# A change to a kernel

A Trainium2 kernel in raw Bass. Each change is traced through the code before it is run; then its result is given, and at the end why.

## The inputs

The reference program's inputs, by name, type and shape:

~~~text
x: float32 [3125, 128]
src: int32 [103125]
dst: int32 [103125]
edge_attr_32: float32 [103125, 32]
L0_gnn_Wq: float32 [256, 128]
L0_gnn_bq: float32 [256]
L0_gnn_Wk: float32 [256, 128]
L0_gnn_bk: float32 [256]
L0_gnn_Wv: float32 [256, 128]
L0_gnn_bv: float32 [256]
L0_gnn_We: float32 [256, 32]
L0_gnn_Wskip: float32 [128, 128]
L0_gnn_bskip: float32 [128]
L0_gnn_ln1_g: float32 [128]
L0_gnn_ln1_b: float32 [128]
L0_gnn_W1: float32 [256, 128]
L0_gnn_b1: float32 [256]
L0_gnn_W2: float32 [128, 256]
L0_gnn_b2: float32 [128]
L0_gnn_ln2_g: float32 [128]
L0_gnn_ln2_b: float32 [128]
L1_gnn_W0: float32 [128, 256]
L1_gnn_as0: float32 [4, 64]
L1_gnn_ad0: float32 [4, 64]
L1_gnn_b0: float32 [256]
L1_gnn_W1: float32 [256, 256]
L1_gnn_as1: float32 [4, 64]
L1_gnn_ad1: float32 [4, 64]
L1_gnn_b1: float32 [256]
L1_gnn_W2: float32 [256, 128]
L1_gnn_as2: float32 [4, 32]
L1_gnn_ad2: float32 [4, 32]
L1_gnn_b2: float32 [128]
L2_gnn_base_w_src: float32 [128, 128]
L2_gnn_spline_w_src: float32 [128, 128, 11]
L2_gnn_base_w_dst: float32 [128, 128]
L2_gnn_spline_w_dst: float32 [128, 128, 11]
L2_gnn_double_attn: float32 [1, 4, 32]
L2_gnn_bias: float32 [128]
L2_gnn_prelu_a: float32 []
L3_gnn_Wq: float32 [4, 128, 32]
L3_gnn_Wk: float32 [4, 128, 32]
L3_gnn_Wv: float32 [4, 128, 32]
~~~

## The kernel

This version passes the check below. Parts that the changes do not touch are left out, as marked.

~~~python
from contextlib import ExitStack
import numpy as np
import concourse.bass as bass
from concourse import mybir
F32 = mybir.dt.float32
I32 = mybir.dt.int32
BF16 = mybir.dt.bfloat16
ALU = mybir.AluOpType
ACT = mybir.ActivationFunctionType
X = mybir.AxisListType.X
P = 128
N = 3125
E = 103125
# ... lines 14 to 18 left out
NG = NB // G
NEG = -1e30
LOW = -1e38
NEG_SLOPE = 0.2
GE = 2 * P
CT = 24
GC = CT // 2
NGR = (E + NB * (GE - 1)) // GE
SIZES = [GC] * 34 + [7, 6, 6]
NCH = len(SIZES)
# ... lines 29 to 36 stand in the diff
OWN_AT = NCH % RING * CT
SLOTS = RING * GC
HALO = GE + 2
EPAIRS = E + 1 + GE + 2
ROW = CT + 2
assert BASE[NCH] == NGR and QN >= -(-NGR // RG) * RG and SHORT == list(range(FULL, NCH)) and SIZES == sorted(SIZES)[::-1]
assert NB % G == 0
class Ctx:
    def __init__(self, nc):
# ... lines 46 to 49 left out
    def sb(self, name, shape, dt=F32, stack=None):
        return (stack or self.keep).enter_context(self.nc.sbuf_tensor(name, shape, dt))
    def dram(self, name, shape, dt=F32):
        return self.nc.dram_tensor(name, shape, dt, kind="Internal").ap()
# ... lines 54 to 64 left out
    def sb(self, name, shape, dt=F32):
        return self.stack.enter_context(self.nc.sbuf_tensor(f"{self.name}_{name}", shape, dt))
# ... lines 67 to 76 left out
class Chain:
    def __init__(self, eng, sem, steps=None):
        self.eng, self.sem, self.steps, self.k, self.base, self.first = eng, sem, steps, 0, 0, steps is None
        self.fixed = steps is not None
# ... lines 81 to 103 left out
def behind(eng, sem, value):
    if not (isinstance(value, int) and value <= 0):
        eng.wait_ge(sem, value)
def bcast(ap, shape, axis):
    return ap.unsqueeze(axis).to_broadcast(shape)
def prepare(c, T, x_in, heads_in, dst_rows, pairs, W, table):
    nc = c.nc
    ph = Phase(c, "prep")
# ... lines 112 to 121 left out
    before = ph.sb("before", [NB, 1])
# ... lines 123 to 129 left out
    S = ph.sb("S", [P, NB + 1])
# ... lines 131 to 162 left out
    with nc.Block() as block:
        @block.gpsimd
        def _(g):
            g.iota(i_col[:], [[P, 1]], base=0, channel_multiplier=1).then_inc(s("iotas"), 1)
            g.iota(i_blk[:], [[P, 1]], base=0, channel_multiplier=P).then_inc(s("iotas"), 1)
            g.iota(i_row[:], [[1, P]], base=0, channel_multiplier=0).then_inc(s("iotas"), 1)
            g.iota(i_grp[:], [[P, QK]], base=0, channel_multiplier=1).then_inc(s("iotas"), 1)
# ... lines 170 to 184 left out
        def _(sp):
# ... lines 186 to 194 left out
            rows = d_pen.rearrange("(k q u) e -> u q k e", k=QK, u=2)
            for u in range(2):
                sp.dma_start(rows[u], penf[:, :, u * P:u * P + P + 1]).then_inc(s("pen_out"), 16)
# ... lines 198 to 201 left out
            for h in range(4):
                sp.dma_start(T.pen[h * ROW:h * ROW + CT, 0:FULL, :],
                             d_pen[0:FULL * CT, :].rearrange("(c t) e -> t c e", t=CT)).then_inc(s("pen_in"), 16)
                for k in SHORT:
                    sp.dma_start(T.pen[h * ROW:h * ROW + 2 * SIZES[k], k, :],
                                 d_pen[2 * BASE[k]:2 * BASE[k + 1], :]).then_inc(s("pen_in"), 16)
# ... lines 208 to 214 left out
        def _(pe):
# ... lines 216 to 232 left out
            pe.matmul(pt[:, 5, 0:NCH], T.ones[:], firsts[:, 0, :], start=True, stop=True).then_inc(s("firsts_ps"), 1)
            pe.wait_ge(s("firsts"), 2)
            pe.matmul(pt[:, 6, 0:NCH], T.ones[:], firsts[:, 1, :], start=True, stop=True).then_inc(s("firsts_ps"), 1)
# ... lines 236 to 238 left out
        def _(v):
# ... lines 240 to 288 left out
            v.nop(nofuse=True).then_inc(s("meta"), 1)
# ... lines 290 to 299 left out
            v.tensor_copy(srcf[:], gp[:, :, 1:GE + 1, 0]).then_inc(s("srcf"), 1)
            ch.link(v.tensor_tensor(newf[:], dstf[:, :, 1:GE + 2], dstf[:, :, 0:GE + 1], ALU.not_equal))
            v.tensor_scalar(penf[:], newf[:], LOW, None, ALU.mult).then_inc(s("penf"), 1)
            v.tensor_scalar(later, newf[:, :, 0:GE], 0.0, NEG, ALU.is_equal, ALU.mult).then_inc(s("later"), 1)
# ... lines 304 to 308 left out
            for n, tab in enumerate((T.rel, T.src, T.flag)):
# ... lines 310 to 314 left out
            for k in SHORT:
                v.tensor_copy(firsts[:, 0, k:k + 1], T.rel[0:1, 2 * BASE[k]:2 * BASE[k] + 1])
            v.tensor_copy(firsts[:, 0, 0:FULL], T.rel[0:1, 0:FULL * CT].rearrange("p (c t) -> p c t", t=CT)[:, :, 0]
# ... lines 318 to 321 left out
            for k in SHORT:
                v.tensor_copy(firsts[:, 1, k:k + 1], meta_row[:, BASE[k]:BASE[k] + 1, 0])
            v.tensor_copy(firsts[:, 1, 0:FULL], meta_row[:, 0:BASE[FULL], 0].rearrange("p (c g) -> p c g", g=GC)[:, :, 0]
                          ).then_inc(s("firsts"), 1)
            for d in range(2):
                at = 1 - d
                whole = meta_row[:, 0:BASE[FULL], 2 + 2 * d:4 + 2 * d].rearrange("p (c g) o -> p c g o", g=GC)
                v.tensor_copy(T.pent[:, 0:FULL, d, at:CT + at].rearrange("p c (g u) -> p c g u", u=2), whole)
                for k in SHORT:
                    n = 2 * SIZES[k]
                    v.tensor_copy(T.pent[:, k, d, at:n + at].rearrange("p (g u) -> p g u", u=2),
                                  meta_row[:, BASE[k]:BASE[k + 1], 2 + 2 * d:4 + 2 * d])
                    v.memset(T.pent[:, k, d, n + at:CT + at], 0.0)
            v.wait_ge(s("firsts_ps"), 2)
            v.tensor_copy(T.first[:], pt[:, 6, 0:NCH])
            v.tensor_scalar(T.chosen[:], pt[:, 5, 0:NCH], T.pid[:], None, ALU.is_equal).then_inc(s("chosen"), 1)
# ... lines 338 to 342 left out
                node_in.scalar(a, i)
            a.wait_ge(s("h_out"), 16 * NG)
    ph.close()
def message_pass(c, T, name, kind, H, C, W, F, table, nd, acc, attr=None, att=None, ring=None, own_to=None):
    nc = c.nc
    ph = Phase(c, name)
    s = ph.sem
    gat, conv, dot, gatv2 = [kind == k for k in ("gat", "conv", "dot", "gatv2")]
# ... lines 351 to 361 stand in the diff
    shrink = ph.sb("shrink", [P, H])
# ... lines 363 to 370 stand in the diff
        inval = ph.sb("inval", [P, CT])
        top1 = ph.sb("top1", [P, 1])
        most = ph.sb("most", [1, 4])
        delta = ph.sb("delta", [1, 2])
    else:
        low = ph.sb("low", [P, HT])
        shrink_log = ph.sb("shrink_log", [P, H])
        fwd, bwd, whole = [ph.sb(n, [HT, P]) for n in ("fwd", "bwd", "whole")]
# ... lines 379 to 387 left out
    if gat:
# ... lines 389 to 392 left out
        low_own = ph.sb("low_own", [P, HT])
    if not gatv2:
        p_sb = ph.sb("p_sb", [P, RING, HT])
    if dot:
        spare = T.flag[:]
        prod = spare[:, 0:4 * P].rearrange("p (b u f) -> p b u f", b=2, u=2)
        raw = spare[:, 4 * P:4 * P + HT]
    if conv:
# ... lines 401 to 406 stand in the diff
    with nc.Block() as block:
        @block.gpsimd
        def _(gp):
            for ch in range(NCH):
                r = ch % RING
                gp.wait_ge(s("ix"), ch + 1)
                for g in range(SIZES[ch]):
                    if ch >= RING:
                        gp.wait_ge(s("scat"), BASE[ch - RING] + g + 1)
                    gp.nop(nofuse=True)
                    for u in range(2):
                        t = 2 * g + u
                        width = P if conv else W
                        gp.indirect_dma_start(out=ring[:, r, t, 0:width], out_offset=None, in_=table[:, :],
                                              in_offset=bass.IndirectOffsetOnAxis(ap=ixb[:, r, t:t + 1], axis=0)
                                              ).then_inc(s(f"got{r * GC + g}"), 16)
        @block.sync
        def _(sp):
            def landed(ch):
                for g in range(SIZES[ch]):
# ... lines 427 to 433 stand in the diff
            def attributes(ch, r, g):
                n = BASE[ch] + g
                first = sp.value_load(T.e0[0:1, bass.ds(n, 1)], min_val=0, max_val=E)
                if ch >= RING:
                    sp.wait_ge(s("scat"), BASE[ch - RING] + g + 1)
# ... lines 439 to 457 stand in the diff
                for i in range(NG):
                    sp.wait_ge(s("scat"), BASE[NCH - RING + ((i + 1) * G - 1) // CT + 1])
                    own_rows(i, kept[:, OWN_AT:])
# ... lines 461 to 468 stand in the diff
        @block.vector
        def _(v):
# ... lines 471 to 480 stand in the diff
                    v.wait_ge(s(f"got{r * GC + g}"), 32 * use + 32)
                    v.wait_ge(s(f"attr_in{r * GC + g}"), 16 * use + 16)
                    behind(v, s("logits"), 2 * n)
                    for u in range(2):
                        t = 2 * g + u
                        v.wait_ge(s("ex"), 2 * n + u + 1)
                        for h in range(H):
                            last = v.scalar_tensor_tensor(junk[:, u, h, :], ring[:, r, t, :], 1.0,
                                                          ex_ps[:, 2 * (n % 2) + u, h * W:(h + 1) * W], ALU.mult, ALU.mult,
                                                          accum_out=lg[:, r, h * ROW + t:h * ROW + t + 1])
                        last.then_inc(s("logits"), 1)
                if dot:
                    val = prod[:, n % 2]
                    if at == 0:
                        v.wait_ge(s(f"got{r * GC + g}"), 32 * use + 32)
                        v.wait_ge(s("ex"), n + 1)
                        behind(v, s("logits"), n - 1)
                        v.nop(nofuse=True)
                        v.tensor_tensor(val, ring[:, r, 2 * g:2 * g + 2, 0:P],
                                        ex_ps[:, n % EXB, 0:2 * P].rearrange("p (u f) -> p u f", u=2), ALU.mult
                                        ).then_inc(s("prod"), 1)
                    if at == 1:
                        if g == 0:
                            behind(v, s("by_v"), i)
# ... lines 505 to 507 left out
                if gatv2:
                    val = z[:, n % 2].rearrange("p u (h c) -> p u h c", h=H)
                    if at == 0:
                        v.wait_ge(s(f"got{r * GC + g}"), 32 * use + 32)
                        v.wait_ge(s("ex"), n + 1)
                        behind(v, s("logits"), n - 1)
                        v.nop(nofuse=True)
                        v.tensor_tensor(z[:, n % 2], ring[:, r, 2 * g:2 * g + 2, :],
                                        ex_ps[:, n % EXB, 0:2 * F].rearrange("p (u f) -> p u f", u=2), ALU.add
                                        ).then_inc(s("z"), 1)
                    if at == 1:
# ... lines 519 to 522 left out
                    if at == 2:
                        if g == 0:
                            behind(v, s("by_v"), i)
# ... lines 526 to 528 left out
            def messages(i, r, g):
                if conv:
                    return
                if g == 0:
                    v.wait_ge(s("p"), (2 if gat else 1) * (i + 1))
                rows = ring[:, r, 2 * g:2 * g + 2, :]
                if gatv2:
                    rows = rows.rearrange("p u (h c) -> p u h c", h=H)
# ... lines 537 to 543 left out
            def add(i, g):
                m = BASE[i] + g
                block_of = v.value_load(T.blk[0:1, bass.ds(m, 1)], min_val=0, max_val=NB - 1)
                v.wait_ge(s("scat"), m + 1)
                v.nop(nofuse=True)
                v.wait_ge(s("added"), m + SCB)
                here = acc[:, bass.ds(block_of, 1), :].rearrange("p o f -> p (o f)")
                v.tensor_tensor(here, here, sc_ps[:, m % SCB, 0:F], ALU.add).then_inc(s("added"), 1)
            def shrink_sums(ch):
# ... lines 553 to 555 left out
                v.wait_ge(s("added"), BASE[ch] + SCB)
# ... lines 557 to 559 left out
                else:
                    here = acc[:, bass.ds(block_of, 1), :].rearrange("p o (h c) -> p (o h) c", h=H)
                    v.tensor_tensor(here, here, bcast(shrink[:], [P, H, F // H], 2), ALU.mult).then_inc(s("shrunk"), 1)
                v.wait_ge(s("shrunk"), ch + 1)
            def node_maxima(ch, r, at):
# ... lines 565 to 567 left out
                if at == -1:
                    mc.begin(ch)
                    if ct < CT:
                        for of in [leaky[:], own[:]] if gat else []:
                            v.memset(by_head(of)[:, :, ct:CT], LOW)
                        v.memset(by_head(lg[:, r if conv else 0, :])[:, :, ct:CT], LOW).then_inc(s("short"), 1)
                        v.wait_ge(s("short"), ch - FULL + 1)
                    if gat:
                        v.wait_ge(s("chunk_in"), ch + 1)
                        v.wait_ge(s("ex"), BASE[ch + 1])
# ... lines 578 to 593 left out
                    if dot:
                        v.wait_ge(s("logits"), BASE[ch + 1])
# ... lines 596 to 620 left out
                if at == 7:
                    v.wait_ge(s("whole_T"), ch + 1)
                    v.nop(nofuse=True)
                    maxima = mx_ps[:, WHOLE:WHOLE + HT]
                    if gat:
# ... lines 626 to 629 left out
                if at == 9:
                    v.wait_ge(s("delta_all"), ch + 1)
                    v.nop(nofuse=True)
                    coming = lg[0:1, (r + 1) % RING if conv else 0, :]
                    v.tensor_copy(by_head(coming)[:, :, CT + 1], by_head(runs[:, 0, 0:HT])[:, :, CT])
                    v.tensor_scalar(shrink_log[:], mx_ps[:, DELTA:DELTA + H], 0.0, T.chosen[:, bass.ds(ch, 1)],
                                    ALU.min, ALU.mult).then_inc(s("shrink_log"), 1)
            def all_maximum(ch, at):
                if at == -1:
                    mc.begin(ch)
                    ct = 2 * SIZES[ch]
                    mc.link(v.tensor_scalar(inval[:, 0:ct], T.rel[:, bass.ds(2 * BASE[ch], ct)], P - 0.5, NEG,
                                            ALU.is_gt, ALU.mult))
                    v.wait_ge(s("logits"), BASE[ch + 1])
                    behind(v, s("p"), ch)
                    v.nop(nofuse=True)
# ... lines 646 to 649 left out
                if at == 1:
# ... lines 651 to 656 left out
                if at == 3:
                    v.wait_ge(s("delta_all"), ch + 1)
                    v.nop(nofuse=True)
                    v.tensor_copy(T.level[:, ch, :], mx_ps[:, P:P + 2]).then_inc(s("low"), 1)
            def step(i, r, use, reads, maxima, sums_, before):
                part = lambda at: all_maximum(i - 1, at) if gatv2 else node_maxima(i - 1, (r - 1) % RING, at)
                read = SIZES[i] if reads else 0
                summed = SIZES[i - 2] if sums_ else 0
                if conv and sums_:
                    one_hot(i - 2, 0)
                if maxima:
                    part(-1)
# ... lines 669 to 674 stand in the diff
                        messages(i - 2, (r + 1) % RING, g)
                    if g < read:
                        logits(i, r, g, use, 1)
                    if g < 2 and before:
                        add(i - 3, SIZES[i - 3] - 2 + g)
                    if 2 <= g < summed:
                        add(i - 2, g - 2)
                    if g < read:
# ... lines 683 to 685 left out
                    if g == 1 and sums_:
                        shrink_sums(i - 2)
            if gat:
# ... lines 689 to 692 left out
            v.memset(acc, 0.0).then_inc(s("added"), SCB)
            if conv:
# ... lines 695 to 699 left out
            v.wait_ge(s("blank"), 1)
            steps(v, step)
            add(NCH - 1, SIZES[NCH - 1] - 2)
            add(NCH - 1, SIZES[NCH - 1] - 1)
            v.wait_ge(s("added"), NGR + SCB)
        @block.tensor
        def _(pe):
            def expand(i, r, g, use):
# ... lines 708 to 744 stand in the diff
                    if conv:
                        pe.wait_ge(s("logits"), 2 * BASE[ch + 1])
                        if ch >= FULL:
                            pe.wait_ge(s("short"), ch - FULL + 1)
                    else:
                        pe.wait_ge(s("by_v"), ch + 1)
                    behind(pe, s("shrink_log"), ch)
                    pe.nop(nofuse=True)
                    pe.transpose(mx_ps[0:HT, V_T:V_T + P], lg[:, r if conv else 0, :], T.ident[:]).then_inc(s("v_T"), 1)
                if at == 2:
                    pe.wait_ge(s("ends"), 2 * ch + 2)
                    pe.nop(nofuse=True)
                    pe.transpose(row_of(0), fwd[:, P - 1:P], T.turn[0:HT, 0:HT])
                    pe.transpose(row_of(1), bwd[:, 0:1], T.ident[0:HT, 0:HT]).then_inc(s("rows_T"), 1)
                if at == 4:
                    pe.wait_ge(s("runs"), 2 * ch + 2)
                    pe.nop(nofuse=True)
# ... lines 762 to 764 left out
                if at == 6:
                    pe.wait_ge(s("whole"), ch + 1)
                    pe.nop(nofuse=True)
                    pe.transpose(mx_ps[:, WHOLE:WHOLE + HT], whole[:], T.ident[0:HT, 0:HT]).then_inc(s("whole_T"), 1)
                if at == 8:
                    pe.wait_ge(s("delta"), ch + 1)
                    pe.nop(nofuse=True)
                    pe.matmul(mx_ps[:, DELTA:DELTA + H], T.ones[:], delta[:], start=True, stop=True
                              ).then_inc(s("delta_all"), 1)
            def all_maximum(ch, at):
                if at == 0:
                    pe.wait_ge(s("by_v"), ch + 1)
                    pe.nop(nofuse=True)
                    pe.transpose(mx_ps[0:1, 0:P], top1[:], T.ident[:]).then_inc(s("v_T"), 1)
                if at == 2:
                    pe.wait_ge(s("delta"), ch + 1)
                    pe.nop(nofuse=True)
                    pe.matmul(mx_ps[:, P:P + 2], T.ones[:], delta[:], start=True, stop=True).then_inc(s("delta_all"), 1)
            def step(i, r, use, reads, maxima, sums_, before):
                read = SIZES[i] if reads else 0
                summed = SIZES[i - 2] if sums_ else 0
                if reads and not gat:
                    expand(i, r, 0, use)
                for g in range(GC):
                    if gat and 0 < g < read:
                        expand(i, r, g, use)
                    if not gat and g + 1 < read:
                        expand(i, r, g + 1, use)
                    if maxima:
                        if gatv2:
                            all_maximum(i - 1, g)
                        else:
                            node_maxima(i - 1, (r - 1) % RING, g)
                    if g < summed:
                        scatter(i - 2, (r + 1) % RING, g)
                    if gat and g == 0 and read:
                        expand(i, r, 0, use)
            steps(pe, step)
        @block.scalar
        def _(a):
            def turned_one_hot(i, g):
# ... lines 806 to 836 stand in the diff
                    a.wait_ge(s("p"), i + 1)
                behind(a, s("scat"), m - 1)
                a.nop(nofuse=True)
                for u in range(2):
                    t = 2 * g + u
                    for h in range(H):
                        last = a.activation(msgs[:, m % 2, u, h * W:(h + 1) * W], ring[:, r, t, :], ACT.Copy,
                                            scale=p_sb[:, r, h * ROW + t:h * ROW + t + 1])
                last.then_inc(s("msg"), 1)
            def indices(ch, r):
                a.copy(ixb[:, r, 0:2 * SIZES[ch]], T.src[:, bass.ds(2 * BASE[ch], 2 * SIZES[ch])]).then_inc(s("ix"), 1)
            def tile_passes(ch):
                a.copy(pen[:], T.pen[0:HT, bass.ds(ch, 1), :].rearrange("p o e -> p (o e)")).then_inc(s("passes"), 1)
                a.copy(passes[:].rearrange("p d (h t) -> p d h t", h=H),
                       T.pent[:, bass.ds(ch, 1), :, :].rearrange("p o d t -> p (o d) t").unsqueeze(2)
                       .to_broadcast([1, 2, H, ROW])).then_inc(s("passes"), 1)
            def weights(ch, r):
                ct = 2 * SIZES[ch]
                if gat:
                    a.wait_ge(s("low"), 2 * ch + 1)
                    a.nop(nofuse=True)
# ... lines 858 to 862 left out
                a.nop(nofuse=True)
                if gatv2:
                    a.activation(ring[:, r, 0:ct, :].rearrange("p t (h c) -> p t h c", h=H)[:, :, :, C],
                                 lg[:, 0, 0:H * ct].rearrange("p (t h) -> p t h", h=H), ACT.Exp,
                                 bias=T.level[:, ch, 0:1]).then_inc(s("p"), 1)
# ... lines 868 to 870 left out
                if ch + RING < NCH:
                    indices(ch + RING, r)
                if not gatv2:
                    tile_passes(ch + 1)
            def shrinks(ch):
                a.wait_ge(s("shrink_log"), ch + 1)
                a.nop(nofuse=True)
                a.activation(shrink[:], shrink_log[:], ACT.Exp).then_inc(s("shrink"), 1)
            def step(i, r, use, reads, maxima, sums_, before):
# ... lines 880 to 886 stand in the diff
                        weights(i - 1, (r - 1) % RING)
                    if maxima and g == 11 and not gatv2:
                        shrinks(i - 1)
            for r in range(RING):
                indices(r, r)
            if not gatv2:
                tile_passes(0)
            steps(a, step)
    ph.close()
LN_EPS = 1e-5
class Dense:
    def __init__(self, c, T, name, acc=None, ph=None, pt=None):
        self.c, self.T, self.nc = c, T, c.nc
        self.ph = ph or Phase(c, name)
        self.s, self.sb = self.ph.sem, self.ph.sb
        self.pt = self.ph.ps("pt", [P, 8, 512]) if pt is None else pt
# ... lines 903 to 907 left out
    def group(self, ap, i):
        return ap[:, bass.ds(i * G, G)]
    def hT_slot(self, j):
        return self.pt[:, 5 + j // 4, (j % 4) * P:(j % 4) * P + P]
    def norm_vector(self, v, ch, i, src, out, tag, relu=False, gain=None, shift=None):
# ... lines 913 to 916 left out
        v.nop(nofuse=True)
# ... lines 918 to 921 left out
        if gain is None:
# ... lines 923 to 928 left out
        for j in range(G):
            rstd = small[:, 2, j:j + 1]
            if gain is None:
# ... lines 932 to 943 left out
        self.T, self.W, self.s, self.pt, self.table = T, W, ph.sem, pt, table
        sb = ph.sb
# ... lines 946 to 1017 left out
def node_after_conv(c, T, W, acc, table):
    H, C, HC = 2, 160, 256
    ph = Phase(c, "conv_out")
    s, sb = ph.sem, ph.sb
# ... lines 1022 to 1041 left out
    rows = sb("rows", [P, G, 4, 66])
# ... lines 1043 to 1047 left out
    with c.nc.Block() as block:
# ... lines 1049 to 1058 left out
        def _(sp):
# ... lines 1060 to 1064 left out
            for i in range(NG):
                sp.wait_ge(s("rows"), i + 1)
                sp.dma_start(rows_of(table, i), rows[:].rearrange("p g h c -> p g (h c)")).then_inc(s("rows_out"), 16)
            sp.wait_ge(s("rows_out"), 16 * NG)
        @block.vector
        def _(v):
            ch = Chain(v, s("dve"))
            ch.begin(0)
            def attention(i):
                mine = acc[:, blocks(i)]
# ... lines 1075 to 1106 left out
            def last_norms(i):
# ... lines 1108 to 1119 left out
                v.nop(nofuse=True).then_inc(s("x1"), 1)
# ... lines 1121 to 1126 left out
            v.memset(att[:, :, 66], 1.0).then_inc(s("one"), 1)
            v.wait_ge(s("one"), 1)
# ... lines 1129 to 1212 left out
        def _(a):
# ... lines 1214 to 1221 left out
            def next_h(i):
                a.wait_ge(s("shift3"), i + 1)
                for j in range(G):
                    last = a.activation(h[:, j, :], T.xs[:, i * G + j, :], ACT.Relu, bias=shift3[:, j:j + 1],
                                        scale=std[:, 2, j:j + 1])
                last.then_inc(s("h"), 1)
            def take_up(i):
                a.wait_ge(s("up_ps"), i + 1)
                for m in range(2):
                    a.activation(up[:, m, 0:4, :], pt[:, m, :].rearrange("p (g n) -> p g n", g=4), ACT.Identity,
                                 bias=w["b1"][:, m:m + 1])
                    last = a.activation(up[:, m, 4, :], pt[:, 2, m * P:(m + 1) * P], ACT.Identity, bias=w["b1"][:, m:m + 1])
                last.then_inc(s("up"), 1)
            def take_rows(i):
# ... lines 1236 to 1239 left out
                a.copy(rows[:, :, :, 0:64], pt[:, 3:8, 0:HC].rearrange("p g (h c) -> p g h c", h=4)).then_inc(s("rows"), 1)
            a.wait_ge(s("one"), 1)
# ... lines 1242 to 1261 left out
def with_self_loop(v, ch, i, acc, own, loop_part, total, rden, H, C):
    grp = acc[:, i * G:(i + 1) * G]
    mine = own[:, i * G:(i + 1) * G, :].rearrange("p g (h c) -> p g h c", h=H)
# ... lines 1265 to 1269 left out
def node_between_gats(c, T, W, name, bias_n, w_n, as_n, ad_n, HC, acc, ring, table):
    H, C = 4, 64
    CO = HC // H
    ph = Phase(c, name)
    s, sb = ph.sem, ph.sb
# ... lines 1275 to 1277 left out
    bias = sb("bias", [P, 2])
# ... lines 1279 to 1287 left out
    rows = back[:, n_hT:n_hT + n_rows].rearrange("p (b g h c) -> p b g h c", b=2, g=G, h=H)
# ... lines 1289 to 1291 left out
    with c.nc.Block() as block:
        @block.sync
        def _(sp):
# ... lines 1295 to 1297 left out
            sp.dma_start(bias[:], W[bias_n]).then_inc(s("bias_in"), 16)
            for i in range(NG):
                sp.wait_ge(s("rows"), i + 1)
# ... lines 1301 to 1305 left out
        def _(gp):
            for i in range(NG):
                mine = own[:, blocks(i), :].rearrange("p g (h c) -> p g h c", h=H)
# ... lines 1309 to 1313 left out
        def _(v):
# ... lines 1315 to 1327 left out
            last.then_inc(s("one"), 1)
# ... lines 1329 to 1359 left out
        def _(a):
            def take_turned(i):
                a.wait_ge(s("hT_ps"), i + 1)
                behind(a, s("xp_ps"), i - 1)
                for m in range(2):
                    a.activation(hT[:, i % 2, m, 0:4, :], pt[:, 5 + m, :].rearrange("p (g n) -> p g n", g=4), ACT.Relu,
                                 bias=bias[:, m:m + 1])
                    last = a.activation(hT[:, i % 2, m, 4, :], pt[:, 7, m * P:(m + 1) * P], ACT.Relu, bias=bias[:, m:m + 1])
                last.then_inc(s("hT"), 1)
            def take_rows(i):
# ... lines 1370 to 1373 left out
                a.copy(rows[:, i % 2, :, :, 0:CO], pt[:, 0:G, 0:HC].rearrange("p g (h c) -> p g h c", h=H)
                       ).then_inc(s("rows"), 1)
            a.wait_ge(s("one"), 1)
# ... lines 1377 to 1395 left out
def node_kan(c, T, W, acc, own, table, att):
    H, C = 4, 32
    HC = H * (C + 1)
    ph = Phase(c, "kan")
    s, sb = ph.sem, ph.sb
# ... lines 1401 to 1414 left out
    hT, ex = sb("hT", [P, G * P]), sb("ex", [P, G * P])
# ... lines 1416 to 1420 left out
    rows = sb("rows", [P, G, HC])
    blocks = lambda i: slice(i * G, (i + 1) * G)
    with c.nc.Block() as block:
        @block.sync
        def _(sp):
# ... lines 1426 to 1428 left out
            for i in range(NG):
                sp.wait_ge(s("both"), i + 1)
                sp.dma_start(rows_of(table, i), rows[:]).then_inc(s("both_out"), 16)
            sp.wait_ge(s("both_out"), 16 * NG)
        @block.gpsimd
        def _(gp):
            def self_loops(i):
                mine = own[:, blocks(i), :].rearrange("p g (h c) -> p g h c", h=H)
# ... lines 1437 to 1450 left out
        def _(v):
# ... lines 1452 to 1475 left out
            def gates(i):
                v.wait_ge(s("ex"), i + 1)
# ... lines 1478 to 1542 left out
        def _(a):
            ch = Chain(a, s("act"))
            ch.begin(0)
            def next_h(i):
                a.wait_ge(s("shift"), i + 1)
                for j in range(G):
                    last = a.activation(T.hs[:, i * G + j, :], T.xs[:, i * G + j, :], ACT.Relu, bias=shift[:, j:j + 1],
                                        scale=std[:, j:j + 1])
# ... lines 1551 to 1554 left out
            def features(i):
# ... lines 1556 to 1560 left out
                a.activation(ex[:], hT[:], ACT.Exp, scale=-1.0).then_inc(s("ex"), 1)
# ... lines 1562 to 1564 left out
            def squares(n):
# ... lines 1566 to 1568 left out
                a.nop(nofuse=True).then_inc(s("near2"), 1)
                a.activation(cube2[:, n % 3], near2[:, n % 3], ACT.Square, scale=6.0 ** -0.5).then_inc(s("square2"), 1)
                a.wait_ge(s("near1"), n + 1)
                a.activation(cube1[:, n % 2], near1[:, n % 2], ACT.Square, scale=(4.0 / 6.0) ** 0.5).then_inc(s("square1"), 1)
            def results(i):
# ... lines 1574 to 1576 left out
                a.copy(rows[:], pt[:, 0:G, 0:HC]).then_inc(s("both"), 1)
# ... lines 1578 to 1593 left out
def node_after_kan(c, T, W, acc, table):
    H, C = 4, 32
# ... lines 1596 to 1598 left out
    bias = d.sb("bias", [P, P])
# ... lines 1600 to 1615 left out
    rows = d.sb("rows", [P, 2, G, P + H * (C + 1)])
    val = rows[:, :, :, P:].rearrange("p b g (h c) -> p b g h c", h=H)
    with c.nc.Block() as block:
        @block.sync
        def _(sp):
            sp.dma_start(w[:], W["L3_w"]).then_inc(s("weights_in"), 16)
            sp.dma_start(bias[:], W["L2_bias"].partition_broadcast(P)).then_inc(s("weights_in"), 16)
            sp.dma_start(slope[:], W["L2_prelu_a"].partition_broadcast(P)).then_inc(s("weights_in"), 16)
            for i in range(NG):
                sp.wait_ge(s("qvk"), i + 1)
                sp.dma_start(rows_of(table, i), rows[:, i % 2]).then_inc(s(f"qvk_out{i % 2}"), 16)
# ... lines 1627 to 1629 left out
        def _(v):
            ch = Chain(v, s("dve"))
            ch.begin(0)
            for b in range(2):
                v.memset(val[:, b, :, :, C], 1.0).then_inc(s("one"), 1)
# ... lines 1635 to 1639 left out
            v.tensor_scalar(rise[:], level[:], -1.0, T.level[:, NCH - 1, 0:1], ALU.mult, ALU.add).then_inc(s("rise"), 1)
# ... lines 1641 to 1646 left out
            for i in range(NG):
                mine = sums[:, i * G:(i + 1) * G]
# ... lines 1649 to 1673 left out
        def _(a):
            a.wait_ge(s("one"), 2)
# ... lines 1676 to 1678 left out
            for i in range(NG):
# ... lines 1680 to 1687 left out
                a.copy(rows[:, i % 2, :, 0:P], pt[:, 0:G, 0:P]).then_inc(s("qvk"), 1)
    d.ph.close()
def node_out(c, T, acc, out):
    H, C = 4, 32
    ph = Phase(c, "out")
# ... lines 1693 to 1718 left out
def build(nc, A, out):
    c = Ctx(nc)
    T = Tables()
    T.ident = c.sb("ident", [P, P])
    T.ones = c.sb("ones", [1, P])
    T.iota = c.sb("iota", [P, P])
    T.turn = c.sb("turn", [4 * ROW, 4 * ROW])
    T.pid = c.sb("pid", [P, 1])
    T.one = c.sb("one", [P, 1])
    T.xs = c.sb("xs", [P, NB, P])
    T.hs = c.sb("hs", [P, NB, P])
    T.src = c.sb("src", [P, 2 * QN], I32)
    T.rel = c.sb("rel", [P, 2 * QN])
    T.flag = c.sb("flag", [P, 2 * QN])
    T.blk = c.sb("blk", [1, QN], I32)
    T.e0 = c.sb("e0", [1, QN], I32)
    T.chosen = c.sb("chosen", [P, NCH])
    T.first = c.sb("first", [P, NCH])
    T.level = c.sb("level", [P, NCH, 2])
    T.pen = c.sb("pen", [4 * ROW, NCH + 1, P + 1])
# ... lines 1739 to 1744 stand in the diff
    nodes = ExitStack()
    T.nd322 = c.sb("nd322", [P, NB, 322], stack=nodes)
    prepare(c, T, A["x"], A["heads"], A["dst_rows"], A["pairs"], A, tab[128])
    message_pass(c, T, "conv", "conv", 2, 160, 161, 322, tab[128], T.nd322[:], acc[:], attr=A["attr"])
    nodes.close()
    node_after_conv(c, T, A, acc[:], tab[264])
    sums.close()
    acc = c.sb("acc264", [P, NB * 272])
    att = c.sb("att", [P, P])
    sums_of = lambda f: acc[:, 0:NB * f].rearrange("p (b f) -> p b f", f=f)
    for n, after in (("gat0", ("mid0", "L1_b0", "L1_W1", "L1_as1", "L1_ad1", 256)),
                     ("gat1", ("mid1", "L1_b1", "L1_W2", "L1_as2", "L1_ad2", 128))):
        with ExitStack() as kept:
            ring = c.sb(f"{n}_ring", [P, RING * CT, 264], stack=kept)
            message_pass(c, T, n, "gat", 4, 64, 264, 264, tab[264], T.nd24[:], sums_of(264), ring=ring[:])
            node_between_gats(c, T, A, *after, sums_of(264), ring[:], tab[264 if n == "gat0" else 136])
    spare = acc[:, NB * 136:].rearrange("p (b f) -> p b f", f=136)
    message_pass(c, T, "gat2", "gat", 4, 32, 136, 136, tab[136], T.nd24[:], sums_of(136), own_to=spare)
    T.nd = c.sb("nd", [P, NB, 132])
# ... lines 1764 to 1769 left out
def arrange(inputs):
# ... lines 1771 to 1779 left out
    ea = np.zeros((E + GE, 32), a["edge_attr_32"].dtype)
# ... lines 1781 to 1822 left out
~~~

## The check

Each version is built for the chip and then run in the instruction-level simulator with its race detector on. The run must end, and the outputs must be finite and agree with the reference within bounds. A version can fail by a data race, a semaphore race, a deadlock, NaN or inf, wrong values, a read of memory that it has not written, or a refusal by the build. The simulator fills memory that was never written with NaN and refuses most reads of bytes that still belong to an earlier tile.

## Change 1, to the kernel above

~~~diff
--- before.py
+++ after.py
@@ -29,8 +29,9 @@
 BASE = [sum(SIZES[:k]) for k in range(NCH + 1)]
 SHORT = [k for k in range(NCH) if SIZES[k] < GC]
 FULL = SHORT[0]
-RG = 6
+RG = 4
 RB = 2
+OHB = 3
 QK = 4
 QN = QK * P
 RING = 3
@@ -351,11 +352,15 @@
     HT = H * ROW
     kept = ring
     ring = ph.sb("ring", [P, RING, CT, W]) if kept is None else kept.rearrange("p (r t) w -> p r t w", r=RING)
-    rel_row = ph.sb("rel_row", [P, RB, RG, 2 * P], BF16)
-    OHB = 2 if conv else 4
-    ohT = ph.sb("ohT", [P, OHB, 2, P], BF16 if gat else F32)
-    oh = ph.sb("oh", [P, 4, 2, P])
-    offT = ph.sb("offT", [P, 2, 2 * P], BF16)
+    if conv:
+        rel_row = ph.sb("rel_row", [P, RB, RG, 2 * P], BF16)
+        ohT = ph.sb("ohT", [P, OHB, 2, P])
+        ohT16 = ph.sb("ohT16", [P, OHB, 2 * P], BF16)
+        oh = ph.sb("oh", [P, OHB, 2, P])
+        offT = ph.sb("offT", [P, OHB, 2 * P], BF16)
+    else:
+        turned = ph.sb("turned", [P, RB, RG, 2, P], BF16 if gat else F32)
+        plain = ph.sb("plain", [P, RB, RG, 2, P])
     EXB, SCB = {"gat": (2, 4), "conv": (2, 3), "dot": (3, 3), "gatv2": (3, 3)}[kind]
     ixb = ph.sb("ixb", [P, RING, CT], I32)
     lg = ph.sb("lg", [P, RING if conv else 1, HT])
@@ -363,8 +368,6 @@
     ex_ps = ph.ps("ex_ps", [P, 4 if conv else EXB, 512])
     sc_ps = ph.ps("sc_ps", [P, SCB, 512])
     mx_ps = ph.ps("mx_ps", [P, 512])
-    if not conv:
-        off = ph.sb("off", [P, 2, 2, P], BF16)
     if gatv2:
         z = ph.sb("z", [P, 2, 2, F])
         raw = ph.sb("raw", [P, H * CT])
@@ -401,6 +404,7 @@
         junk = ph.sb("junk", [P, 2, H, W])
         msgs = ph.sb("msgs", [P, 2, 2, F])
     tiles_in = lambda ap, ct: by_head(ap)[:, :, 0:ct]
+    one_group = lambda ap, n: ap[n // RG, :, n % RG * GE:(n % RG + 1) * GE]
     def steps(eng, step):
         for i in range(NCH + 2):
             step(i, i % RING, i // RING, i < NCH, 0 < i <= NCH, i > 1, i > 2)
@@ -427,7 +431,7 @@
                     sp.wait_ge(s(f"got{ch % RING * GC + g}"), 32 * (ch // RING) + 32)
                 sp.nop(nofuse=True).then_inc(s("chunk_in"), 1)
             def numbers(k):
-                behind(sp, s("ohT"), RG * (k - RB + 1))
+                behind(sp, s("offT"), RG * (k - RB + 1))
                 sp.dma_start(rel_row[:, k % RB].rearrange("p g e -> p (g e)"),
                              T.d_rel[RG * k:RG * (k + 1), :].rearrange("g e -> (g e)").partition_broadcast(P)
                              ).then_inc(s(f"rel_in{k % RB}"), 16)
@@ -439,19 +443,58 @@
                 sp.dma_start(ring[:, r, 2 * g:2 * g + 2, P:P + 32],
                              attr[bass.ds(first, GE), :].rearrange("(u p) f -> p u f", p=P)
                              ).then_inc(s(f"attr_in{r * GC + g}"), 16)
+            def keep_turned(n):
+                b = n % OHB
+                sp.wait_ge(s("ohT"), n + 1)
+                sp.dma_start(one_group(T.d_turned32, n), ohT[:, b].rearrange("p u e -> p (u e)")
+                             ).then_inc(s(f"turned32_out{b}"), 16)
+                sp.wait_ge(s("ohT16"), n + 1)
+                sp.dma_start(one_group(T.d_turned16, n), ohT16[:, b]).then_inc(s(f"turned16_out{b}"), 16)
+            def keep_plain(m):
+                sp.wait_ge(s("oh"), m + 1)
+                sp.dma_start(one_group(T.d_plain, m), oh[:, m % OHB].rearrange("p u e -> p (u e)")
+                             ).then_inc(s(f"plain_out{m % OHB}"), 16)
+            def turned_in(k):
+                behind(sp, s("ex"), RG * (k - RB + 1))
+                n = min(RG, NGR - RG * k)
+                sp.dma_start(turned[:, k % RB, 0:n].rearrange("p g u e -> p (g u e)"),
+                             (T.d_turned16 if gat else T.d_turned32)[k, :, 0:n * GE]).then_inc(s(f"turned_in{k % RB}"), 16)
+            def plain_in(k):
+                behind(sp, s("scat"), RG * (k - RB + 1))
+                n = min(RG, NGR - RG * k)
+                sp.dma_start(plain[:, k % RB, 0:n].rearrange("p g u e -> p (g u e)"), T.d_plain[k, :, 0:n * GE]
+                             ).then_inc(s(f"plain_in{k % RB}"), 16)
             def own_rows(i, to):
                 sp.dma_start(to[:, i * G:(i + 1) * G, :], rows_of(table, i)).then_inc(s("own_in"), 16)
-            for ch in range(NCH):
-                for g in range(SIZES[ch]):
-                    if (BASE[ch] + g) % RG == 0:
-                        numbers((BASE[ch] + g) // RG)
+            if conv:
+                for k in range(RB):
+                    numbers(k)
+                for ch in range(RING):
+                    for g in range(SIZES[ch]):
+                        attributes(ch, ch, g)
+            for i in range(NCH + 2):
+                for g in range(GC):
+                    n = BASE[i] + g if i < NCH and g < SIZES[i] else None
+                    m = BASE[i - 2] + g if i > 1 and g < SIZES[i - 2] else None
                     if conv:
-                        attributes(ch, ch % RING, g)
-                if gat and ch:
-                    landed(ch - 1)
-                if ch == RING and own_to is not None:
-                    for i in range(NG):
-                        own_rows(i, own_to)
+                        if n is not None:
+                            keep_turned(n)
+                            if n % RG == RG - 1 and RG * (n // RG + RB) < NGR:
+                                numbers(n // RG + RB)
+                        if m is not None:
+                            keep_plain(m)
+                            if i + 1 < NCH and g < SIZES[i + 1]:
+                                attributes(i + 1, (i + 1) % RING, g)
+                    else:
+                        if n is not None and n % RG == 0:
+                            turned_in(n // RG)
+                        if m is not None and m % RG == 0:
+                            plain_in(m // RG)
+                    if gat and g == 0 and 0 < i <= NCH:
+                        landed(i - 1)
+                if i == RING and own_to is not None:
+                    for j in range(NG):
+                        own_rows(j, own_to)
             if gat:
                 landed(NCH - 1)
             if kept is not None:
@@ -461,8 +504,16 @@
             if gat:
                 sp.wait_ge(s("own_in"), 16 * NG)
             for b in range(RB):
-                sp.wait_ge(s(f"rel_in{b}"), 16 * len(range(b, -(-NGR // RG), RB)))
+                batches = len(range(b, -(-NGR // RG), RB))
+                if conv:
+                    sp.wait_ge(s(f"rel_in{b}"), 16 * batches)
+                else:
+                    sp.wait_ge(s(f"turned_in{b}"), 16 * batches)
+                    sp.wait_ge(s(f"plain_in{b}"), 16 * batches)
             if conv:
+                for b in range(OHB):
+                    for out in ("turned32_out", "turned16_out", "plain_out"):
+                        sp.wait_ge(s(f"{out}{b}"), 16 * len(range(b, NGR, OHB)))
                 for b in range(SLOTS):
                     uses = [ch for ch in range(b // GC, NCH, RING) if SIZES[ch] > b % GC]
                     sp.wait_ge(s(f"attr_in{b}"), 16 * len(uses))
@@ -471,10 +522,19 @@
             mc = Chain(v, s("dve_max"), {"gat": 5, "dot": 2, "conv": 2, "gatv2": 6}[kind])
             def one_hot(i, g):
                 m = BASE[i] + g
+                behind(v, s("scat"), m - OHB + 1)
+                if m >= OHB:
+                    v.wait_ge(s(f"plain_out{m % OHB}"), 16 * (m // OHB))
                 for u in range(2):
-                    last = v.tensor_scalar(oh[:, m % 4, u, :], T.iota[:], T.rel[:, bass.ds(m * 2 + u, 1)], None,
+                    last = v.tensor_scalar(oh[:, m % OHB, u, :], T.iota[:], T.rel[:, bass.ds(m * 2 + u, 1)], None,
                                            ALU.is_equal)
                 last.then_inc(s("oh"), 1)
+            def turned_half(i, g):
+                n = BASE[i] + g
+                if n >= OHB:
+                    v.wait_ge(s(f"turned16_out{n % OHB}"), 16 * (n // OHB))
+                v.wait_ge(s("offT"), n + 1)
+                v.tensor_scalar(ohT16[:, n % OHB, :], offT[:, n % OHB, :], 0.0, None, ALU.is_equal).then_inc(s("ohT16"), 1)
             def logits(i, r, g, use, at):
                 n = BASE[i] + g
                 if conv and at == 0:
@@ -669,6 +729,8 @@
                 for g in range(GC):
                     if conv and g + 1 < summed:
                         one_hot(i - 2, g + 1)
+                    if conv and g < read:
+                        turned_half(i, g)
                     if g < read:
                         logits(i, r, g, use, 0)
                     if g < summed:
@@ -708,37 +770,49 @@
                 n = BASE[i] + g
                 block_of = pe.value_load(T.blk[0:1, bass.ds(n, 1)], min_val=0, max_val=NB - 1)
                 mine = nd[:, bass.ds(block_of, 1), :].rearrange("p o w -> p (o w)")
-                pe.wait_ge(s("ohT"), n + 1)
+                if conv:
+                    pe.wait_ge(s("ohT"), n + 1)
+                    which = ohT[:, n % OHB]
+                else:
+                    if n % RG == 0:
+                        pe.wait_ge(s(f"turned_in{n // RG % RB}"), 16 * (n // RG // RB) + 16)
+                    which = turned[:, n // RG % RB, n % RG]
                 pe.nop(nofuse=True)
                 if gat:
                     for u in range(2):
                         t = 2 * g + u
                         at = t % 12 * 24
-                        last = pe.matmul(ex_ps[:, t // 12, at:at + 24], ohT[:, n % OHB, u, :], mine, start=True, stop=True)
+                        last = pe.matmul(ex_ps[:, t // 12, at:at + 24], which[:, u, :], mine, start=True, stop=True)
                     last.then_inc(s("ex"), 1)
                 if dot or gatv2:
                     behind(pe, s("prod" if dot else "z"), n - EXB + 1)
                     pe.nop(nofuse=True)
                     width = P if dot else F
                     for u in range(2):
-                        last = pe.matmul(ex_ps[:, n % EXB, u * width:(u + 1) * width], ohT[:, n % OHB, u, :],
+                        last = pe.matmul(ex_ps[:, n % EXB, u * width:(u + 1) * width], which[:, u, :],
                                          mine[:, 0:width], start=True, stop=True)
                     last.then_inc(s("ex"), 1)
                 if conv:
                     for u in range(2):
                         behind(pe, s("logits"), 2 * n - 3 + u)
                         pe.nop(nofuse=True)
-                        pe.matmul(ex_ps[:, 2 * (n % 2) + u, 0:F], ohT[:, n % OHB, u, :], mine, start=True, stop=True
+                        pe.matmul(ex_ps[:, 2 * (n % 2) + u, 0:F], which[:, u, :], mine, start=True, stop=True
                                   ).then_inc(s("ex"), 1)
             def scatter(i, r, g):
                 m = BASE[i] + g
-                pe.wait_ge(s("oh"), m + 1)
+                if conv:
+                    pe.wait_ge(s("oh"), m + 1)
+                    which = oh[:, m % OHB]
+                else:
+                    if m % RG == 0:
+                        pe.wait_ge(s(f"plain_in{m // RG % RB}"), 16 * (m // RG // RB) + 16)
+                    which = plain[:, m // RG % RB, m % RG]
                 pe.wait_ge(s("msg"), m + 1)
                 pe.wait_ge(s("added"), m + 1)
                 pe.nop(nofuse=True)
                 for u in range(2):
                     rows = msgs[:, m % 2, u, :] if conv else ring[:, r, 2 * g + u, W - F:W]
-                    last = pe.matmul(sc_ps[:, m % SCB, 0:F], oh[:, m % 4, u, :], rows, start=(u == 0), stop=(u == 1))
+                    last = pe.matmul(sc_ps[:, m % SCB, 0:F], which[:, u, :], rows, start=(u == 0), stop=(u == 1))
                 last.then_inc(s("scat"), 1)
             def node_maxima(ch, r, at):
                 if at == 0:
@@ -806,31 +880,17 @@
                 n = BASE[i] + g
                 if n % RG == 0:
                     a.wait_ge(s(f"rel_in{n // RG % RB}"), 16 * (n // RG // RB) + 16)
+                behind(a, s("ohT16"), n - OHB + 1)
                 a.nop(nofuse=True)
-                a.activation(offT[:, n % 2, :], rel_row[:, n // RG % RB, n % RG, :], ACT.Abs, bias=T.pid[:],
+                a.activation(offT[:, n % OHB, :], rel_row[:, n // RG % RB, n % RG, :], ACT.Abs, bias=T.pid[:],
                              scale=-1.0).then_inc(s("offT"), 1)
-            def one_hot(m):
-                for u in range(2):
-                    last = a.activation(off[:, m % 2, u, :], T.iota[:], ACT.Abs, bias=T.rel[:, bass.ds(m * 2 + u, 1)],
-                                        scale=-1.0)
-                last.then_inc(s("off"), 1)
-            def one_hots(i, g, reads, sums_):
-                n, m = BASE[i] + g if reads else None, BASE[i - 2] + g if sums_ else None
-                if reads:
-                    turned_one_hot(i, g)
-                if sums_ and not conv:
-                    one_hot(m)
-                if reads:
-                    a.wait_ge(s("offT"), n + 1)
-                    behind(a, s("ex"), (2 if conv else 1) * (n - OHB + 1))
-                    a.nop(nofuse=True)
-                    a.activation(ohT[:, n % OHB].rearrange("p u e -> p (u e)"), offT[:, n % 2, :], ACT.Relu, bias=T.one[:],
-                                 scale=-1.0).then_inc(s("ohT"), 1)
-                if sums_ and not conv:
-                    a.wait_ge(s("off"), m + 1)
-                    behind(a, s("scat"), m - 3)
-                    a.nop(nofuse=True)
-                    a.activation(oh[:, m % 4], off[:, m % 2], ACT.Relu, bias=T.one[:], scale=-1.0).then_inc(s("oh"), 1)
+                a.wait_ge(s("offT"), n + 1)
+                behind(a, s("ex"), 2 * (n - OHB + 1))
+                if n >= OHB:
+                    a.wait_ge(s(f"turned32_out{n % OHB}"), 16 * (n // OHB))
+                a.nop(nofuse=True)
+                a.activation(ohT[:, n % OHB].rearrange("p u e -> p (u e)"), offT[:, n % OHB, :], ACT.Relu, bias=T.one[:],
+                             scale=-1.0).then_inc(s("ohT"), 1)
             def messages(i, r, g):
                 m = BASE[i] + g
                 if g == 0:
@@ -880,7 +940,8 @@
                 read = SIZES[i] if reads else 0
                 summed = SIZES[i - 2] if sums_ else 0
                 for g in range(GC):
-                    one_hots(i, g, g < read, g < summed)
+                    if conv and g < read:
+                        turned_one_hot(i, g)
                     if conv and g < summed:
                         messages(i - 2, (r + 1) % RING, g)
                     if maxima and g == (5 if gatv2 else 9):
@@ -1739,6 +1800,9 @@
     T.pent = c.sb("pent", [1, NCH + 1, 2, ROW])
     T.nd24 = c.sb("nd24", [P, NB, 24], BF16)
     T.d_rel = c.dram("d_rel", [QN, GE], BF16)
+    T.d_turned16 = c.dram("d_turned16", [-(-NGR // RG), P, RG * GE], BF16)
+    T.d_turned32 = c.dram("d_turned32", [-(-NGR // RG), P, RG * GE])
+    T.d_plain = c.dram("d_plain", [-(-NGR // RG), P, RG * GE])
     tab = {w: c.dram(f"tab{w}", [NP_, w]) for w in (128, 264, 136, 132, 260)}
     sums = ExitStack()
     acc = c.sb("acc322", [P, NB, 322], stack=sums)
~~~

### Trace

1. The hunks in order.
 - Constants: `RG` 6 to 4, `OHB = 3` becomes global.
 - Buffers: conv keeps `rel_row`, `ohT`, `oh`, `offT` (three slots each except `rel_row`) and gains `ohT16`. Other kinds get `turned` and `plain` only, and `off` goes.
 - `one_group` indexes a DRAM batch.
 - Sync: `numbers` now waits on `offT`; new `keep_turned`, `keep_plain`, `turned_in`, `plain_in`; the loop is rebuilt by step and slot; the final waits are extended.
 - Vector: waits in `one_hot`, new `turned_half`, called before `logits`.
 - Tensor: `expand` and `scatter` pick `which`.
 - Scalar: `turned_one_hot` now also writes `ohT`; the non-conv one-hots go.
 - `build`: three DRAM tensors.

2. Sizes. NGR = (103125 + 25*255)//256 = 427, taking NB as 25. The SIZES sum is 408 + 19 = 427, as the assert demands. There are 107 batches, and 428 <= QN = 512. Conv bytes per partition before: 6144 + 2048 + 4096 + 1024 = 13312. After: 4096 + 3072 + 1536 + 3072 + 1536 = 13312. For gat, 14336 falls to 12288. For dot and gatv2, 6144 + 4096 + 4096 + 1024 + 1024 = 16384 meets 8192 + 8192 = 16384. No phase grows.

3. Is every DRAM byte written before it is read? `keep_turned(n)` and `keep_plain(m)` run for all 427 groups, into `ap[n // RG, :, ...]`. Batch 106 holds groups 424 to 426, so columns 768 to 1023 stay unwritten. `turned_in(106)` uses `n = min(RG, NGR - RG * k)` = 3 and reads 768 columns; `plain_in` does the same. Conv runs first, and its sync stream ends on `16 * len(range(b, NGR, OHB))` for all nine store semaphores, so the data has landed. Dtypes match on both sides, so no DMA casts.

4. `rel_row` reuse. `numbers(0)` and `numbers(1)` wait on nothing. At n=3 `numbers(2)` waits `offT` >= 4, which covers the readers 0 to 3 of slot 0. At n=419 `numbers(106)` is issued (424 < 427); at n=423 the guard gives 428 and stops. Each slot's semaphore has one DMA in flight, because `offT` follows the scalar's wait on the former one. Final counts are 54 and 53 batches.

5. Conv slots in Scalar. For n=3, slot 0: `offT` was read by `turned_half(0)`, covered by `ohT16` >= 1, and by the scalar's own `ohT` activation of group 0. Is that own read over? The wait `offT` >= 2 inside group 1 is met only by an instruction queued after it, and the Trainium skill's TensorE page gives ScalarE as strict FIFO. `ohT[0]` was read by PE, covered by `ex` >= 2, and by the store, covered by `turned32_out0` >= 16. At n=200 (slot 2) the values are `ex` >= 396 and 16*66 with 66 earlier uses (2, 5, ..., 197). Closed.

6. Conv slots in Vector. `ohT16[n % 3]` waits `turned16_out` >= 16*(n//3). `oh[m % 3]` waits `scat` >= m-2, which is group m-3, and `plain_out`. All stores on one semaphore are serialized by the writer's wait for the previous one, so a partial count of 16 cannot be filled by a neighbour, the case that the skill's DMA page warns of. `ohT16` is `offT == 0` against Relu(1-|d|). These agree for integer differences, and 0 and 1 are exact in BF16.

7. Can the conv streams deadlock? Steady step i, slot g. Vector's `one_hot(i-2, g+1)` needs scatter g-2 and store g-2. Store g-2 follows sync's `attributes(i+1, g-3)`, which needs scatter g-3, and `keep_turned` of slot g-2, which needs Vector slot g-2. Scatter g-2 needs additions only through g-5 and the scalar's messages of slot g-2. PE's expand g-1, before it, needs logits of g-3. All of these are earlier slots. `turned_half(g)` needs `offT(g)`, and that needs `ohT16` of g-3. The later `logits(g)` in the same slot already needed `ohT(g)`, so no new dependence on the scalar's `weights` at slot 9 appears.

8. Boundaries. `one_hot(i-2, 0)` at the start of a step needs scatter of group 9 of chunk i-3 (slot 9 of the former step), which needs addition 6, made at slot 8. At slot 3, `one_hot` of group 4 needs scatter 1, which needs the addition of the former chunk's group 10, made at slot 0. For chunk 35 (six groups) the first one-hot needs chunk 34's group 4, scattered at slot 4. Closed.

9. Attributes. Chunks 0 to 2 go up front, 36 loads without a wait. From i=2, `attributes(i + 1, ...)` waits on `scat` >= BASE[i-2]+g+1, the same group as `m`. `SIZES[i+1] <= SIZES[i-2]` by the sorted assert, so none is skipped; i=35 issues chunk 36. The final `attr_in` counts hold.

10. Non-conv batches. `turned_in(2)` at n=8 waits `ex` >= 4, and slot 0 held groups 0 to 3. `ex` rises once per group in gat, dot and gatv2. `plain_in(2)` waits `scat` >= 4. PE waits 16*(k//2)+16 at the first group of each batch. PE's `expand(g+1)` needs sync slot g+1, which lies behind `plain_in` waits on scatters at least five groups old. Closed.

11. `landed`. The loop now calls it for i = 1 to 37, which is chunks 0 to 36, and the kept line `landed(NCH - 1)` calls it again. Does the 38th increment hurt? Its `got` waits are already met, and the printed wait is `chunk_in` >= ch+1, at most 37. Both increments come from sync in order, so no wait is met too early. How `Phase` clears semaphores is left out.

12. Waits lost with the scalar's one-hots. For gat, overwriting `ex_ps` rests on PE's `by_v` wait at slot 0, before `expand(i, r, 0, use)`; `ex_ps` reads precede it on Vector. `p_sb` slot r was last read by messages of chunk ch-3 in step ch-1, and `weights(ch)` waits on `low`, issued by Vector in step ch+1; its queue is strict FIFO. `shrink` is guarded by `shrink_log`, after `shrink_sums` at slot 1. For `passes` and `pen` the deciding lines beside `weights` are left out; the removed `scat` and `ex` waits did not name those readers.

13. Operands. `ohT16` is a one-source SBUF tensor_scalar, and the matmuls pair BF16 with BF16 in gat's `expand` and F32 with F32 elsewhere. No PSUM write is added, and DMA touches only SBUF and DRAM.

14. Weighing. The only oddity is the doubled `landed`, which overcounts harmlessly on the printed lines. The riskiest new access is the refill of `oh` while its store may be running, closed by `v.wait_ge(s(f"plain_out{m % OHB}"), 16 * (m // OHB))`. The forecast is a pass, with remaining doubt on unseen guards once ordered through the scalar's removed waits.

Verdict before the run: it passes the check (chance of passing: 84 in 100).

### Result

The version passed the check.

## Why change 1 passed

A near version failed with a data race:

~~~text
RaceCondition: Single-core race (core 0)
WRITE(conv_oh) without proper synchronization with prior op READ(conv_oh) which is PE instruction #213, but this WRITE is only synchronized with PE instructions through #212.
Prior Instruction I-30109 :  PE Matmult out=[dt.float32@conv_sc_ps_set:[[1536, 128], [1, 322]]] in=[dt.float32@conv_msgs_set:[[1288, 128], [1, 322]], dt.float32@conv_oh_set:[[768, 128], [1, 128]]] start_tensor_calc=True stop_tensor_calc=False tile_size=(128, 128) tile_position=(0, 0) 
[cut]
~~~

From that version to this one:

~~~diff
--- before.py
+++ after.py
@@ -491,6 +491,6 @@
                         if m is not None and m % RG == 0:
                             plain_in(m // RG)
-                if gat and 0 < i < NCH:
-                    landed(i - 1)
+                    if gat and g == 0 and 0 < i <= NCH:
+                        landed(i - 1)
                 if i == RING and own_to is not None:
                     for j in range(NG):
@@ -523,4 +523,5 @@
             def one_hot(i, g):
                 m = BASE[i] + g
+                behind(v, s("scat"), m - OHB + 1)
                 if m >= OHB:
                     v.wait_ge(s(f"plain_out{m % OHB}"), 16 * (m // OHB))
~~~

The tightest place is the reuse of `oh` in conv. It falls from four slots to `OHB` = 3, and Vector writes it while PE reads it.

At slot g, Vector runs `one_hot(i - 2, g + 1)` before `add(i - 2, g - 2)`. The scatter waits already made in `add` therefore reach only group g-3. Four slots meant overwriting exactly group g-3, so `v.wait_ge(s("scat"), m + 1)` in `add` protected the original kernel. Three slots mean overwriting group g-2, one group beyond that wait. The passing version has `behind(v, s("scat"), m - OHB + 1)`, whose value covers group m-3 = g-2. `plain_out` covers the other reader, the store.

The near version lacked that `behind` and kept only the store wait. Its message names WRITE(conv_oh) against the PE read by #213, with synchronization only through #212. The prior op has `start_tensor_calc=True stop_tensor_calc=False`, so it is the u = 0 scatter matmul. The store's completion orders the DMA read, not PE's. Which group it was is not printed.

The other differing lines, on `landed`, run only under `gat`, so they do not bear on conv. The rule comes from the message and the code: an engine's rewrite must be ordered after every reader of the slot on another engine or in a DMA.

On a chip. No chip run of this version is shown, and a pass in the simulator leaves that open.

The trace in hindsight. The forecast was right. Step 6 decided it: the `oh` rewrite waits "`scat` >= m-2, which is group m-3, and `plain_out`", which covers both readers. Step 8 showed that this wait makes no cycle at chunk boundaries. Step 14 quoted only the `plain_out` line as the closing one; the near run tests the `scat` half, which step 6 holds.



Step 11's 38 increments of `chunk_in` recount correctly, and the pass settles them for the simulator, as it does the removed scalar guards. Step 12 rests partly on left-out lines for `passes` and `pen`, and step 11 for how `Phase` clears semaphores.

To carry over. When a ring of buffers loses a slot, recount which group the existing waits reach at the moment of the rewrite. When a store is added as a second reader, check that its wait stands beside the matmul reader's wait and does not replace it.
